# A change to a kernel

A Trainium2 kernel in raw Bass. Each change is traced through the code before it is run; then its result is given, and at the end why.

## The inputs

From the reference program:

~~~python
kernel_name = 'mk_sandwich_d2_jaxref_r8_80c9d9'
~~~

The reference program's inputs, by name, type and shape:

~~~text
L0_attn_x: float32 [4, 1024, 128]
L0_attn_w_q: float32 [128, 1024]
L0_attn_w_k: float32 [128, 1024]
L0_attn_w_v: float32 [128, 1024]
L0_attn_w_u: float32 [1024, 128]
L0_attn_b_u: float32 [128]
L0_ffn_gate_w: float32 [128, 8]
L0_ffn_gate_b: float32 [8]
L0_ffn_rw1: float32 [8, 128, 256]
L0_ffn_rb1: float32 [8, 256]
L0_ffn_rw2: float32 [8, 128, 256]
L0_ffn_rb2: float32 [8, 256]
L0_ffn_rw3: float32 [8, 256, 128]
L0_ffn_rb3: float32 [8, 128]
L0_ffn_sw1: float32 [2, 128, 256]
L0_ffn_sb1: float32 [2, 256]
L0_ffn_sw2: float32 [2, 128, 256]
L0_ffn_sb2: float32 [2, 256]
L0_ffn_sw3: float32 [2, 256, 128]
L0_ffn_sb3: float32 [2, 128]
L1_attn_norm1_w: float32 [128]
L1_attn_norm2_w: float32 [128]
L1_attn_g_wq: float32 [128, 128]
L1_attn_g_kv_down: float32 [128, 32]
L1_attn_g_k_up: float32 [32, 32]
L1_attn_g_v_up: float32 [32, 32]
L1_attn_g_wo: float32 [128, 128]
L1_attn_l_wq: float32 [128, 128]
L1_attn_l_wk: float32 [128, 32]
L1_attn_l_wv: float32 [128, 32]
L1_attn_l_wo: float32 [128, 128]
L1_ffn_norm_gamma: float32 [128]
L1_ffn_slot_norm_gamma: float32 [128]
L1_ffn_slot_embeds: float32 [8, 64, 128]
L1_ffn_w1: float32 [8, 128, 512]
L1_ffn_b1: float32 [8, 512]
L1_ffn_w2: float32 [8, 512, 128]
L1_ffn_b2: float32 [8, 128]
~~~

## The kernel

This version passes the check below. Parts that the changes do not touch are left out, as marked.

~~~python
import numpy as np
import concourse.bass as bass
from concourse import mybir
from contextlib import ExitStack
F32 = mybir.dt.float32
F32R = mybir.dt.float32r
BF16 = mybir.dt.bfloat16
U32 = mybir.dt.uint32
I32 = mybir.dt.int32
ALU = mybir.AluOpType
ACT = mybir.ActivationFunctionType
AX = mybir.AxisListType
ds = bass.ds
P = 128
BATCH, SEQ, D = 4, 1024, 128
NB = SEQ // P
NBLK = BATCH * NB
HALF = 512
LN_EPS = 1e-5
class Chain:
    def __init__(self, eng, sem, base=0):
        self.eng, self.sem, self.base, self.n = eng, sem, base, 0
    def did(self, ins):
        ins.then_inc(self.sem, 1)
        self.n += 1
    def settle(self):
        self.eng.wait_ge(self.sem, self.base + self.n)
def split_passes(hi_lo_a, hi_lo_b):
    (ah, al), (bh, bl) = hi_lo_a, hi_lo_b
    return [(ah, bh), (ah, bl), (al, bh)]
NORM_STEPS = 2 * NB + 5
def layernorm_parts(dve, chain, x_of, out_of, t, count, half=0.5):
    def statistics(blks):
        for blk in blks:
            chain.did(dve.bn_stats(t.stats[:, blk, :], x_of(blk)))
    def variance():
        chain.settle()
        mean_e, sq_e, mean_o, sq_o = (t.stats[:, :, c] for c in (1, 2, 4, 5))
        chain.did(dve.scalar_tensor_tensor(t.square[:], sq_e, D * LN_EPS, sq_o, ALU.add, ALU.add))
        chain.did(dve.tensor_tensor(t.gap[:], mean_e, mean_o, ALU.subtract))
        chain.did(dve.tensor_tensor(t.twice[:], mean_e, mean_o, ALU.add))
        chain.settle()
        chain.did(dve.scalar_tensor_tensor(t.gap[:], t.gap[:], 0.25, t.gap[:], ALU.mult, ALU.mult))
        chain.did(dve.tensor_scalar(t.mean[:], t.twice[:], half, None, ALU.mult))
        chain.settle()
        dve.scalar_tensor_tensor(t.var[:], t.square[:], 1.0 / D, t.gap[:], ALU.mult, ALU.add).then_inc(t.var_ready, 1)
    def normalize(blks):
        dve.wait_ge(t.rstd_ready, count + 1)
        for blk in blks:
            chain.did(dve.tensor_scalar(out_of(blk), x_of(blk), t.mean[:, blk:blk + 1], t.rstd[:, blk:blk + 1],
                                        ALU.subtract, ALU.mult))
    quarters = [range(blk, blk + 2) for blk in range(0, NB, 2)]
    return [*(lambda q=q: statistics(q) for q in quarters), variance,
            *(lambda q=q: normalize(q) for q in (range(0, 4), range(4, NB))), chain.settle]
def layernorm(*args):
    for part in layernorm_parts(*args):
        part()
def inverse_root(pool, t, minus_half, count):
    pool.wait_ge(t.var_ready, count + 1)
    pool.tensor_tensor(t.rstd[:], t.var[:], minus_half, ALU.pow).then_inc(t.rstd_ready, 1)
class NormTiles:
    def __init__(self, ctx, nc, name):
        sb = lambda n, shape: ctx.enter_context(nc.sbuf_tensor(f"{name}_{n}", shape, F32))
        sem = lambda n: ctx.enter_context(nc.semaphore(f"{name}_{n}"))
        self.stats = sb("stats", [P, NB, 6])
        self.square, self.gap, self.twice, self.mean, self.var, self.rstd = (
            sb(n, [P, NB]) for n in ("square", "gap", "twice", "mean", "var", "rstd"))
        self.var_ready, self.rstd_ready, self.chain = sem("var_ready"), sem("rstd_ready"), sem("chain")
A_HEADS, A_HD = 16, 64
PAIRS = A_HEADS // 2
ALL_PAIRS = BATCH * PAIRS
HALVES = 2 * BATCH
KEYS_SCALE = 1.0 / A_HD
A_UNITS = [[(0, 0, 0, 512)], [(1, 0, 128, 384)], [(2, 0, 256, 256), (3, 256, 384, 128)],
           *([(j, 0, 0, 512)] for j in range(5)), [(5, 0, 128, 384)], [(6, 0, 256, 256), (7, 256, 384, 128)]]
UNITS_A_PAIR = len(A_UNITS)
FIRST_OF_CHUNK, LAST_OF_CHUNK = (0, 3), (2, 9)
chunk_of = lambda u: 0 if u < 3 else 1
width_of = lambda u: sum(w for _, _, _, w in A_UNITS[u])
diagonals = lambda u: [off for j, off, _, _ in A_UNITS[u] if j // 4 == chunk_of(u)]
CUTS_UP_TO = [sum(len(diagonals(v)) for v in range(u + 1)) for u in range(UNITS_A_PAIR)]
ADD_HALVES = 7
adds_of = lambda u: 2 if u == ADD_HALVES else len(A_UNITS[u])
ADDS_UP_TO = [sum(adds_of(v) for v in range(u + 1) if v not in FIRST_OF_CHUNK) for u in range(UNITS_A_PAIR)]
CUTS, ADDS = CUTS_UP_TO[-1], ADDS_UP_TO[-1]
IN_RING = [u for u in range(UNITS_A_PAIR) if u not in FIRST_OF_CHUNK]
RING = 4
MAX_UNITS = [[(0, 0, 0, 128), (1, 128, 0, 256)], [(2, 0, 0, 384)], [(3, 0, 0, 512)], [(4, 0, 0, 512)],
             [(5, 0, 0, 512)], [(4, 0, 512, 128), (5, 128, 512, 256)], [(6, 0, 0, 512)], [(6, 0, 512, 384)],
             [(7, 0, 0, 512)], [(7, 0, 512, 512)]]
MAXES = len(MAX_UNITS)
PARTIAL = (3, 4, 6, 8)
MAXES_EARLY = {0: (0, 7), 3: (1, 0), 6: (1, 3), 7: (1, 4), 8: (1, 5), 9: (1, 6)}
MAXES_LATE = {0: (0, 8), 1: (0, 9), 3: (1, 1), 4: (1, 2)}
PROJECTIONS = {0: 0, 1: 1, 3: 2, 4: 3}
INVERSES = {2: 0, 5: 1}
FINISHING = {1: {6: (0, 1), 7: (1, 2), 8: (2, 4), 9: (4, 5)}, 2: {8: (5, 6), 9: (6, 7)}}
NORMALIZING = {2: {6: (0, 2), 7: (2, 4)}, 3: {2: (4, 5)}}
BLOCKS_FINISHED, BLOCKS_NORMALIZED = {6: 0, 7: 4}, {6: 0, 8: 4}
OUT_SLOTS = PAIRS + 1
def values_of_slot(n, s):
    half = n // 4 + 1
    if n < 0:
        groups = {5: (0, 1, 2), 6: (3, 4), 7: (5,), 8: (6,), 9: (7,)}
        return [(0, blk) for blk in groups.get(s, ())]
    if half >= HALVES or s not in (2, 5):
        return []
    return [(half, n % 4 * 2 + s // 5)]
def outputs_of_slot(n, s):
    blocks = {6: (0,), 7: (1,), 8: (2,), 9: (3,)}
    return [(n // PAIRS - 1, t) for t in blocks.get(s, ())] if n >= PAIRS and n % PAIRS == 0 else []
def inputs_of_slot(n, s):
    return [(n // PAIRS + 1, s // 9)] if n % PAIRS == 3 and n // PAIRS + 1 < BATCH and s in (7, 9) else []
def maxima_of_slot(n, table, s):
    if s not in table:
        return []
    ahead, k = table[s]
    return [(n + ahead, k)] if 0 <= n + ahead < ALL_PAIRS else []
def attention_layer0(nc, g):
    with ExitStack() as ctx:
        def sb(name, shape, dt=F32):
            return ctx.enter_context(nc.sbuf_tensor("a_" + name, shape, dt))
        def pb(name, shape):
            return ctx.enter_context(nc.psum_tensor("a_" + name, shape, F32))
        def sem(name):
            sems.append(nc.alloc_semaphore(name="a_" + name))
            return sems[-1]
        sems = []
        w_hl = sb("w_hl", [P, 6, D * 8], F32R)
        w_u = sb("w_u", [P, PAIRS, D])
        b_u = sb("b_u", [P, D])
        x_norm = sb("x_norm", [P, NB, D])
        y = x_norm
        xT_hi = [sb(f"xT_hi{i}", [P, SEQ], F32R) for i in range(2)]
        xT_lo = [sb(f"xT_lo{i}", [P, SEQ], F32R) for i in range(2)]
        q_hi = [sb(f"q_hi{i}", [P, SEQ], F32R) for i in range(2)]
        q_lo = [sb(f"q_lo{i}", [P, SEQ], F32R) for i in range(2)]
        k_hi = [sb(f"k_hi{i}", [P, SEQ], F32R) for i in range(2)]
        k_lo = [sb(f"k_lo{i}", [P, SEQ], F32R) for i in range(2)]
        v_half = [sb(f"v{i}", [P, NB, HALF]) for i in range(2)]
        first = [sb(f"first{c}", [P, 2, HALF]) for c in range(2)]
        ring = [sb(f"ring{i}", [P, 2, HALF]) for i in range(RING)]
        outT = sb("outT", [P, OUT_SLOTS, SEQ])
        row_inv = [sb(f"row_inv{c}", [P, HALF]) for c in range(2)]
        largest = sb("largest", [P, NB, 2])
        part_max = sb("part_max", [P, NB, 2])
        masked = [sb(f"masked{i}", [P, 2, (256, HALF)[i]], BF16) for i in range(2)]
        spread = sb("spread", [P, 4, P], F32R)
        shift = [sb(f"shift{c}", [P, HALF], F32R) for c in range(2)]
        minus_one = sb("minus_one", [P, P], F32R)
        ident_r = sb("ident_r", [P, P], F32R)
        ones = sb("ones", [P, A_HD])
        norm = NormTiles(ctx, nc, "a_norm")
        st_ps = [pb(f"st{i}", [P, 2, HALF]) for i in range(2)]
        mx_ps = pb("mx", [P, 2, HALF])
        o_ps = pb("o_ps", [P, HALF])
        p_ps = pb("p_ps", [P, HALF])
        offset = norm.gap
# ... lines 159 to 174 left out
        rows_of = lambda h: slice(h * A_HD, (h + 1) * A_HD)
# ... lines 176 to 179 left out
        with nc.Block() as block:
# ... lines 181 to 198 left out
            def _(pool):
# ... lines 200 to 206 left out
                inverse_root(pool, norm, g.minus_half[:, 0:NB], 0)
            @block.vector
            def _(dve):
                dve.wait_ge(first_x_loaded, 16)
                layernorm(dve, Chain(dve, norm.chain), lambda blk: g.x[:, blk, :], lambda blk: x_norm[:, blk, :], norm, 0)
# ... lines 212 to 216 left out
        with nc.Block() as block:
            @block.gpsimd
            def _(pool):
# ... lines 220 to 225 left out
                def add_up(n, u, part=None):
                    c = chunk_of(u)
                    total = first[c]
                    before = n * ADDS + ADDS_UP_TO[u] - adds_of(u)
                    if part is None:
                        pieces = [(slice(0, 2), off, q, w) for _, off, q, w in A_UNITS[u]]
                    else:
                        before += part
                        pieces = [(slice(part, part + 1), off, q, w) for _, off, q, w in A_UNITS[u]]
                    for i, (h, off, q, w) in enumerate(pieces):
# ... lines 236 to 240 left out
                        pool.tensor_tensor(total[:, h, q:q + w], total[:, h, q:q + w], probs_of(n, u)[:, h, off:off + w],
# ... lines 242 to 247 left out
                def root_and_offset(count):
                    if count % 2 == 0:
                        pool.wait_ge(x_normed, count)
                    elif count > 1:
                        pool.wait_ge(y_normed, count - 1)
                    inverse_root(pool, norm, g.minus_half[:, 0:NB], count)
                    pool.wait_ge(norm.rstd_ready, count + 1)
                    pool.tensor_tensor(offset[:], norm.mean[:], norm.rstd[:], ALU.mult).then_inc(offset_ready, 1)
# ... lines 256 to 280 left out
                inverse_root(pool, norm, g.minus_half[:, 0:NB], normed)
                assert normed == 2 * BATCH - 1
            @block.tensor
            def _(pe):
                shared = [None]
                def take_shared(user, count):
                    if shared[0]:
                        pe.wait_ge(*shared[0])
                    shared[0] = (user, count)
                def project(m, k):
# ... lines 291 to 294 left out
                    cols = slice(half * HALF, (half + 1) * HALF)
# ... lines 296 to 300 left out
                def project_values(half, blk):
# ... lines 302 to 304 left out
                    toks, cols = slice(blk * P, (blk + 1) * P), slice(half % 2 * HALF, (half % 2 + 1) * HALF)
# ... lines 306 to 309 left out
                def turn_input(b, c):
# ... lines 311 to 313 left out
                    else:
                        pe.wait_ge(norm.chain, NORM_STEPS)
# ... lines 316 to 359 left out
                def score(n, u):
# ... lines 361 to 369 left out
                    for j, off, first_q, w in A_UNITS[u]:
                        keys = slice(j * P, (j + 1) * P)
                        in_chunk = slice(first_q, first_q + w)
                        cols = slice(c * HALF + first_q, c * HALF + first_q + w)
# ... lines 374 to 380 left out
                def weigh(n, u):
# ... lines 382 to 388 left out
                    for j, off, first_q, w in A_UNITS[u]:
                        for h in range(2):
                            head = (n % 4 * 2 + h) * A_HD
                            last = pe.matmul(o_ps[rows_of(h), first_q:first_q + w],
                                             v_half[n // 4 % 2][:, j, head:head + A_HD],
                                             probs_of(n, u)[:, h, off:off + w], start=j == 0, stop=True,
                                             skip_group_check=True)
# ... lines 396 to 428 left out
            def _(act):
# ... lines 430 to 462 left out
                def normalize_blocks(out, x, done, root, start):
                    act.wait_ge(offset_ready, root)
                    for blk in range(start, start + 4):
                        last = act.activation(out[:, blk, :], x[:, blk, :], ACT.Identity, scale=norm.rstd[:, blk:blk + 1],
# ... lines 467 to 491 left out
                        if n % PAIRS == 2 and n > PAIRS and s in BLOCKS_FINISHED:
                            normalize_blocks(y, y, y_normed, 2 * (n // PAIRS), BLOCKS_FINISHED[s])
                        if n % PAIRS == 3 and n // PAIRS + 1 < BATCH and s in BLOCKS_NORMALIZED:
                            b = n // PAIRS + 1
                            if b > 1:
                                act.wait_ge(residual_done, 2 * (b - 1))
                            normalize_blocks(x_norm, g.x[:, b * NB:(b + 1) * NB, :], x_normed, 2 * b - 1,
                                             BLOCKS_NORMALIZED[s])
                        for b, c in inputs_of_slot(n, s):
                            keep_input(b, c)
            @block.vector
            def _(dve):
                def low_projection(m, k):
                    half, qk = k // 2, 1 - k % 2
                    cols = slice(half * HALF, (half + 1) * HALF)
                    dve.wait_ge(qk_hi_done, 4 * m + k + 1)
                    if qk:
                        ins = dve.scalar_tensor_tensor(k_lo[m % 2][:, cols], p_ps[:], KEYS_SCALE,
                                                       k_hi[m % 2][:, cols].bitcast(F32), ALU.mult, ALU.subtract)
                    else:
                        ins = dve.tensor_tensor(q_lo[m % 2][:, cols], p_ps[:], q_hi[m % 2][:, cols].bitcast(F32),
                                                ALU.subtract)
                    ins.then_inc(qk_lo_done, 1)
                def low_input(b, c):
                    cols = slice(c * HALF, (c + 1) * HALF)
                    dve.wait_ge(xT_hi_done, 2 * b + c + 1)
                    dve.tensor_tensor(xT_lo[b % 2][:, cols], p_ps[:], xT_hi[b % 2][:, cols].bitcast(F32),
                                      ALU.subtract).then_inc(xT_lo_done, 1)
                def read_maxima(m, k):
                    dve.wait_ge(maxed, m * MAXES + k + 1)
                    if k in PARTIAL:
                        i = MAX_UNITS[k][0][0]
                        last = dve.tensor_reduce(part_max[:, i, :], mx_ps[:], AX.X, ALU.max)
                    else:
                        for part, (i, off, key, w) in enumerate(reversed(MAX_UNITS[k])):
                            if i >= 4:
                                dve.wait_ge(max_read, m * MAXES + {4: 4, 5: 5, 6: 7, 7: 9}[i])
                            for h in range(2):
                                so_far = part_max[:, i, h:h + 1] if i >= 4 else -3e38
                                last = dve.tensor_tensor_reduce(masked[1 - part][:, h, 0:w], mx_ps[:, h, off:off + w],
                                                                g.mask_wide[:, HALF - w:HALF], 1.0, so_far, ALU.add,
                                                                ALU.max, largest[:, i, h:h + 1])
                    last.then_inc(max_read, 1)
                def spread_maxima(m, c):
                    dve.wait_ge(max_read, m * MAXES + (3 if c == 0 else MAXES))
                    if 2 * m + c:
                        dve.wait_ge(turned, 2 * m + c)
                    out = spread[:].rearrange("p t (h n) -> p t h n", h=2)[:, :, :, 0]
                    found = largest[:, 4 * c:4 * c + 4, :].unsqueeze(3)
                    dve.tensor_reduce(out, found, AX.X, ALU.max).then_inc(max_ready, 1)
                def invert_sums(n, c):
                    dve.wait_ge(sums_kept, 2 * n + c + 1)
                    dve.reciprocal(row_inv[c][:], row_inv[c][:]).then_inc(inv_ready, 1)
                def add_bias(b, t):
                    dve.wait_ge(y_done, 4 * b + t + 1)
                    dve.tensor_tensor(y[:, 2 * t:2 * t + 2, :], p_ps[:, 0:2 * P].rearrange("p (t n) -> p t n", t=2),
                                      b_u[:].unsqueeze(1).to_broadcast([P, 2, D]), ALU.add).then_inc(y_kept, 1)
                chain = Chain(dve, norm.chain, NORM_STEPS)
                def normalized(b):
                    parts = layernorm_parts(dve, chain, lambda blk: g.x[:, b * NB + blk, :], None, norm, None, -0.5)[:5]
                    first_part = parts[0]
                    def when_loaded():
                        dve.wait_ge(x_loaded, 3 * 16)
                        first_part()
                    return [when_loaded] + parts[1:]
                def finished(b):
                    y_of = lambda blk: y[:, blk, :]
                    half = NB // 2
                    def residual(part):
                        blks = slice(part * half, (part + 1) * half)
                        x_part = g.x[:, b * NB + part * half:b * NB + (part + 1) * half, :]
                        dve.wait_ge(y_normed, 2 * b + part + 1)
                        dve.tensor_tensor(x_part, x_part, y[:, blks, :], ALU.add).then_inc(residual_done, 1)
                    parts = layernorm_parts(dve, chain, y_of, y_of, norm, None, -0.5)[:5]
                    first_part = parts[0]
                    def when_kept():
                        dve.wait_ge(y_kept, 4 * b + 4)
                        first_part()
                    return [when_kept] + parts[1:] + [lambda part=part: residual(part) for part in range(2)]
                def finished_last(b, count):
                    y_of = lambda blk: y[:, blk, :]
                    x_all = g.x[:, b * NB:(b + 1) * NB, :]
                    dve.wait_ge(y_kept, 4 * b + 4)
                    layernorm(dve, chain, y_of, y_of, norm, count)
                    chain.did(dve.tensor_tensor(x_all, x_all, y[:], ALU.add))
                    chain.settle()
                finishing = {b: finished(b) for b in range(BATCH - 1)}
                normalizing = {b: normalized(b) for b in range(1, BATCH)}
                def pieces_of_slot(n, s):
                    b, pair = divmod(n, PAIRS)
                    pieces = []
                    if n > 0 and b >= 1 and s in FINISHING.get(pair, {}):
                        start, stop = FINISHING[pair][s]
                        pieces += finishing[b - 1][start:stop]
                    if n > 0 and b + 1 < BATCH and s in NORMALIZING.get(pair, {}):
                        start, stop = NORMALIZING[pair][s]
                        pieces += normalizing[b + 1][start:stop]
                    return pieces
                for c in range(2):
                    low_input(0, c)
                for n in range(-1, ALL_PAIRS + 1):
                    running, m = 0 <= n < ALL_PAIRS, n + 1
                    for s in range(UNITS_A_PAIR):
                        for of, k in maxima_of_slot(n, MAXES_EARLY, s):
                            read_maxima(of, k)
                        for of, k in maxima_of_slot(n, MAXES_LATE, s):
                            read_maxima(of, k)
                        if running and s == 1:
                            spread_maxima(n, 1)
                        if m < ALL_PAIRS and s == 4:
                            spread_maxima(m, 0)
                        if m < ALL_PAIRS and s in PROJECTIONS:
                            low_projection(m, PROJECTIONS[s])
                        for b, c in inputs_of_slot(n, s):
                            low_input(b, c)
                        for b, t in outputs_of_slot(n, s):
                            add_bias(b, t)
                        if s in INVERSES and 0 <= n - 1 < ALL_PAIRS:
                            invert_sums(n - 1, INVERSES[s])
                        for piece in pieces_of_slot(n, s):
                            piece()
                finished_last(BATCH - 1, 2 * BATCH - 1)
        nc.clear_and_free_semaphores(sems)
        nc.all_engine_barrier()
E_ROUTED, E_SHARED = 8, 2
EXPERTS = E_ROUTED + E_SHARED
HID = 256
HB = HID // P
TOP = 8
HEADS, KV, HD = 16, 4, 8
GQ = HEADS // KV
LAT = 32
RMS_EPS = 1e-6
M_ORDER = [*range(E_ROUTED, EXPERTS), *range(E_ROUTED)]
# ... lines 626 to 639 left out
        both = lambda n, shape: [sb(f"{n}{i}", shape) for i in range(2)]
# ... lines 641 to 663 left out
def mixture_layer0(nc, g):
    with ExitStack() as ctx:
        def sb(name, shape, dt=F32):
            return ctx.enter_context(nc.sbuf_tensor("m_" + name, shape, dt))
        def sem(name):
            return ctx.enter_context(nc.semaphore("m_" + name))
# ... lines 670 to 681 left out
        norm = NormTiles(ctx, nc, "m_norm")
# ... lines 683 to 711 left out
        blocks_of = lambda b, c: slice(b * NB + c * 4, b * NB + c * 4 + 4)
        cols_of = lambda b, c: slice(b * SEQ + c * HALF, b * SEQ + (c + 1) * HALF)
# ... lines 714 to 717 left out
        with nc.Block() as block:
# ... lines 719 to 739 left out
            def _(pool):
# ... lines 741 to 745 left out
                inverse_root(pool, norm, g.minus_half[:, 0:NB], 0)
# ... lines 747 to 750 left out
                for s in range(M_UNITS + 1):
# ... lines 752 to 758 left out
                    if s < M_UNITS and (i == RESIDUAL_ROOT_AT and s >= M_WINDOW
                                        or i == NEXT_ROOT_AT):
                        inverse_root(pool, norm, g.minus_half[:, 0:NB], roots)
# ... lines 762 to 767 left out
            def _(pe):
                def turn_input(b, c):
# ... lines 770 to 773 left out
                    pe.wait_ge(norm.chain, normed_by(b, c))
# ... lines 775 to 777 left out
                def logits(b):
# ... lines 779 to 781 left out
                    for t in range(NB):
                        cols = slice((b * NB + t) * P, (b * NB + t + 1) * P)
                        todo = split_passes((xT_hi[:, cols], xT_lo[:, cols]), (gate_hl[:, 0, :], gate_hl[:, 1, :]))
                        for n, (a, r) in enumerate(todo):
                            last = pe.matmul(aux[:, t * E_ROUTED:(t + 1) * E_ROUTED], a, r, start=t == 0 and n == 0,
                                             stop=n == 2, skip_group_check=True)
# ... lines 788 to 818 left out
                def lower(u):
# ... lines 820 to 826 left out
                    for h in range(HB):
                        pe.wait_ge(glu_done, 2 * u + h + 1)
                        for t in range(4):
                            last = pe.matmul(down[u % 2][:, t * P:(t + 1) * P], glu[u % 2][h][:, t * P:(t + 1) * P],
                                             w3[:, e, h, :], start=h == 0 and t == 0, stop=h == HB - 1,
                                             skip_group_check=True)
# ... lines 833 to 903 left out
            def _(dve):
                chain, own = Chain(dve, norm.chain), Chain(dve, gate_chain)
# ... lines 906 to 913 left out
                def norm_of(b):
                    x_of = lambda blk: g.x[:, b * NB + blk, :]
                    norms[0] += 1
                    return layernorm_parts(dve, chain, x_of, lambda blk: x_norm[:, blk, :], norm, norms[0] - 1)
# ... lines 918 to 923 left out
                def norms_of_attention():
                    norms[0] += 1
                    x_of, out_of = lambda blk: g.x[:, blk, :], lambda blk: g.hidden[:, blk, :]
                    first = g.hidden[:, 0:NB, :]
                    def square():
                        chain.settle()
# ... lines 930 to 935 left out
                    def scale():
                        dve.wait_ge(root_ready, 1)
                        own.did(dve.tensor_tensor(g.normed[:], first, rms_root[:].unsqueeze(2).to_broadcast([P, NB, D]),
                                                  ALU.mult))
                    return layernorm_parts(dve, chain, x_of, out_of, norm, norms[0] - 1)[:-1] + [square, sum_up, scale]
                def residual(b):
                    y_of = lambda blk: acc[:, b * NB + blk, :]
                    last = (b + 1) * M_WINDOW - 1
                    norms[0] += 1
                    def add():
                        chain.settle()
                        batch = g.x[:, b * NB:(b + 1) * NB, :]
                        chain.did(dve.tensor_tensor(batch, batch, acc[:, b * NB:(b + 1) * NB, :], ALU.add))
                        chain.settle()
                    parts = layernorm_parts(dve, chain, y_of, y_of, norm, norms[0] - 1)[:-1] + [add]
                    def first():
                        dve.wait_ge(added, M_ADDED[last - 1])
                        parts[0]()
                    def third():
                        dve.wait_ge(added, M_ADDED[last])
                        parts[2]()
                    return [first, parts[1], third] + parts[3:]
# ... lines 958 to 961 left out
                def keep_logits(b):
                    dve.wait_ge(lg_done, b + 1)
                    dve.tensor_tensor(lg[:], aux[:, 0:NB * E_ROUTED].rearrange("p (t e) -> p t e", t=NB),
                                      gate_b[:].unsqueeze(1).to_broadcast([P, NB, E_ROUTED]), ALU.add).then_inc(lg_kept, 1)
                def largest_two(b):
# ... lines 967 to 971 left out
                    own.did(dve.tensor_tensor(diff[:, :, 0:E_ROUTED], lg[:],
                                              largest.to_broadcast([P, NB, E_ROUTED]), ALU.subtract))
                    dve.tensor_tensor(diff[:, :, E_ROUTED:], top[:, :, 1:2], largest, ALU.subtract).then_inc(gexp_ready, 1)
                def places_of_two(b):
# ... lines 976 to 980 left out
                    for j in range(2):
                        own.did(dve.tensor_tensor(hot[j][:], iota[:].unsqueeze(1).to_broadcast([P, NB, E_ROUTED]),
                                                  idx_f[:, :, j:j + 1].to_broadcast([P, NB, E_ROUTED]), ALU.is_equal))
                def gates_of(b):
# ... lines 985 to 991 left out
                    for j in range(2):
                        own.did(dve.tensor_tensor(hot[j][:], hot[j][:],
                                                  weight[:, :, j:j + 1].to_broadcast([P, NB, E_ROUTED]), ALU.mult))
# ... lines 995 to 1004 left out
                def weigh(u):
# ... lines 1006 to 1013 left out
                    dve.tensor_tensor(part[u % 2][:] if p else sums_of(b, c), as_blocks(down[u % 2]),
                                      gates[:, blocks_of(b, c), expert_of_unit(u)].unsqueeze(2).to_broadcast([P, 4, D]),
# ... lines 1016 to 1064 left out
QK = (HEADS + KV) * HD
SLOT = 32
REPS = SLOT // HD
# ... lines 1068 to 1080 left out
def units_of(r, kb):
    units = []
    for a, e in [(kb * P, min(kb * P + LOCAL_W, SEQ))] if is_local(r) else query_cols(r, kb):
        at_once = 2 if 2 * (e - a) <= HALF else 1
        units += [(j, at_once, a, e) for j in range(0, 2, at_once)]
# ... lines 1086 to 1115 left out
READS_DVE = [k + 1 - count for k, count in enumerate(READS_ACT)]
# ... lines 1117 to 1164 left out
def layer1_attention(nc, g):
    with ExitStack() as ctx:
        def sb(name, shape, dt=F32):
            return ctx.enter_context(nc.sbuf_tensor("g_" + name, shape, dt))
        def sem(name):
            return ctx.enter_context(nc.semaphore("g_" + name))
        norm1 = NormTiles(ctx, nc, "norm1")
        both = lambda name, shape, dt=F32: [sb(f"{name}{i}", shape, dt) for i in range(2)]
# ... lines 1173 to 1182 left out
        values = both("values", [P, NB, KV, SLOT])
# ... lines 1184 to 1190 left out
        s_ps = [ctx.enter_context(nc.psum_tensor(f"g_s_ps{i}", [P, SEQ], F32)) for i in range(2)]
        o_ps = ctx.enter_context(nc.psum_tensor("g_o_ps", [P, SEQ], F32))
        x_ps = [ctx.enter_context(nc.psum_tensor(f"g_x_ps{i}", [P, HALF], F32)) for i in range(2)]
        zeroed, chain = sem("zeroed"), sem("chain")
# ... lines 1195 to 1203 left out
        parts = [part[i // 2][:, i % 2 * NB * QK // 2:(i % 2 + 1) * NB * QK // 2].rearrange("p (t h n) -> p t h n", t=NB, h=heads)
# ... lines 1205 to 1207 left out
        spread = lambda t: t[:].unsqueeze(2).to_broadcast([P, NB, heads, HD // 2])
# ... lines 1209 to 1215 left out
        cols_of = lambda half: slice(half * HALF, (half + 1) * HALF)
# ... lines 1217 to 1228 left out
        with nc.Block() as block:
            @block.sync
            def _(sp):
                for half in range(2):
                    x_read(sp, "input", ROUNDS - 1, 0, half)
                sp.wait_ge(norm1.chain, NORMS_TO_SECOND_RESIDUAL)
                g.soft.load(sp, g, soft_loaded)
            @block.gpsimd
            def _(pool):
# ... lines 1238 to 1250 left out
                def rotate(x):
                    for half in range(2):
                        x_read(pool, "project", x, 1, half)
                    for i in range(2):
                        pool.tensor_tensor(parts[2 + i], (even, odd)[i], spread((sin, cos)[i][is_local(x)]),
                                           ALU.mult).then_inc(half_rot, 1)
                def add_rotation(x):
                    pool.wait_ge(half_rot, 2 * (x + 1))
                    pool.wait_ge(qk_var, x + 1)
                    pool.tensor_tensor(t_odd, parts[2], parts[3], ALU.add).then_inc(rotated, 1)
# ... lines 1261 to 1295 left out
            def _(pe):
# ... lines 1297 to 1315 left out
                def project(k, x, quarter):
# ... lines 1317 to 1319 left out
                    for i in range(2):
                        blk = quarter * 2 + i
                        out = x_ps[k % 2][:, i * 256:i * 256 + 192]
                        rows = slice(blk * P, (blk + 1) * P)
                        if is_local(x):
                            last = pe.matmul(out, normedT[:, rows], w_in[1][:], start=True, stop=True)
                        else:
                            pe.matmul(out[:, 0:D], normedT[:, rows], w_in[0][:, 0:D], start=True, stop=True)
                            last = pe.matmul(out[:, D:], latT[:, rows], w_up[:], start=True, stop=True)
                    last.then_inc(x_filled, 1)
                def turn_back(k, x, h, half):
                    pe.wait_ge(o_kept, (x * KV + h) * 2 + half + 1)
                    turn(k, lambda t: outT[h % 2][:, half * HALF + t * P:half * HALF + (t + 1) * P])
                def turn_att(k, x, half):
                    x_read(pe, "back", x, KV - 1, half)
                    turn(k, lambda t: att[:, half * NB // 2 + t, :])
                def project_out(k, x, half):
                    x_read(pe, "att", x, 0, half)
                    for i in range(NB // 2):
                        last = pe.matmul(x_ps[k % 2][:, i * P:(i + 1) * P],
                                         attT[:, half * HALF + i * P:half * HALF + (i + 1) * P], w_o[is_local(x)][:],
                                         start=True, stop=True)
                    last.then_inc(x_filled, 1)
                def fill_banks(r, n):
                    for k in uses_at(r, n):
                        _, _, what, x, i, half = USES[k]
                        bank_free(k)
                        if what == "heads":
                            turn_heads(k, x, i, half)
                        elif what == "input":
                            turn_input(k, x, half)
                        elif what == "latent":
                            project_latent(k, x, half)
                        elif what == "project":
                            project(k, x, 2 * i + half)
                        elif what == "back":
                            turn_back(k, x, i, half)
                        elif what == "att":
                            turn_att(k, x, half)
                        else:
                            project_out(k, x, half)
                def score(r, n, unit):
                    s, kb = n // NB, key_block(r, n)
                    u = units_before(r, n) + unit
                    if n % (2 * NB) == 0 and unit == 0:
                        x_read(pe, "heads", r, 2, 1)
                    if n % (2 * NB) == NB and unit == 0:
                        x_read(pe, "heads", r, 4, 1)
                    if u >= 2:
                        pe.wait_ge(exp_done, u - 1)
                    j, at_once, a, e = units_of(r, kb)[unit]
                    j += s % 2 * 2
                    for i in range(2):
                        rows = slice(i * 2 * SLOT, (i + 1) * 2 * SLOT)
                        out = s_ps[u % 2][:, i * HALF:i * HALF + at_once * (e - a)]
                        last = pe.matmul(out, kT[r % 2][s // 2][rows, kb * P:(kb + 1) * P], qT[r % 2][rows, j:j + at_once, a:e],
                                         start=True, stop=True, skip_group_check=True)
                    if not is_local(r):
                        last.then_inc(scored, 1)
                def mask_scores(r, n):
                    kb, u = key_block(r, n), units_before(r, n)
                    _, at_once, a, e = units_of(r, kb)[0]
                    for i in range(2):
                        out = s_ps[u % 2][:, i * HALF:i * HALF + at_once * (e - a)]
                        keeps = g.mask_window[:, 0:e - a].unsqueeze(1).to_broadcast([P, at_once, e - a])
                        last = pe.matmul(out.rearrange("p (j n) -> p j n", j=at_once), g.ident_bf[:], keeps, start=False,
                                         stop=True, skip_group_check=True)
                    last.then_inc(scored, 1)
                def weigh(r, n, c):
                    s, kb = n // NB, key_block(r, n)
                    cols = query_cols(r, kb)
                    a, e = cols[c]
                    if is_local(r) or c:
                        pe.wait_ge(exp_done, UNITS_UP_TO[r, n])
                    else:
                        pe.wait_ge(cut, steps_up_to(r, n))
                    first = (kb == 0 and a == 0) or (a == HALF and kb == (3 if is_local(r) else 0))
                    if first and r + s:
                        pe.wait_ge(o_kept, (r * KV + s - 1) * 2 + a // HALF + 1)
                    for place in range(GQ):
                        col = a - kb * P if is_local(r) else a
                        last = pe.matmul(o_ps[place * SLOT:(place + 1) * SLOT, a:e],
                                         values[r % 2][:, kb, head_at(s, place) // GQ, :],
                                         probsT[(r * STEPS + n) % 3][:, place // 2, place % 2, col:col + e - a], start=first,
                                         stop=True, skip_group_check=True)
                    if c == len(cols) - 1:
                        last.then_inc(pv_done, 1)
                def weigh_last_of(r, n):
                    weigh(r, n, 1)
                    weigh(r, n + 1, 0)
                def global_pair(r, n):
                    units = [(m, unit) for m in (n, n + 1) for unit in range(len(units_of(r, key_block(r, m))))]
                    for i in (0, 1):
                        score(r, *units[i])
                    if r or n:
                        weigh_last_of(*((r, n - 2) if n else (r - 1, STEPS - 2)))
                    for i in (2, 3):
                        score(r, *units[i])
                    fill_banks(r, n)
                    fill_banks(r, n + 1)
                    score(r, *units[4])
                    weigh(r, n, 0)
                def weigh_all(r, n):
                    for c in range(len(query_cols(r, key_block(r, n)))):
                        weigh(r, n, c)
                def local_pair(r, n):
                    score(r, n, 0)
                    score(r, n + 1, 0)
                    mask_scores(r, n)
                    mask_scores(r, n + 1)
                    late_r, late_n = (r, n - 2) if n else (r - 1, STEPS - 2)
                    if is_local(late_r):
                        weigh_all(late_r, late_n)
                        weigh_all(late_r, late_n + 1)
                    else:
                        weigh_last_of(late_r, late_n)
                    fill_banks(r, n)
                    fill_banks(r, n + 1)
                for n in range(STEPS):
                    fill_banks(-1, n)
                for r in range(BATCH):
                    for n in range(0, STEPS, 2):
                        global_pair(r, n)
                for r in range(BATCH, ROUNDS):
                    for n in range(0, STEPS, 2):
                        local_pair(r, n)
# ... lines 1446 to 1450 left out
            def _(act):
                def read_bank(k):
# ... lines 1453 to 1466 left out
                    else:
                        blks = slice(i * NB // 2 + half * 2, i * NB // 2 + half * 2 + 2)
# ... lines 1469 to 1478 left out
                def exponents(r, n):
                    step, kb = r * STEPS + n, key_block(r, n)
                    for unit, (j, at_once, a, e) in enumerate(units_of(r, kb)):
# ... lines 1482 to 1486 left out
                        out = probsT[step % 3][:, :, j:j + at_once, col:col + e - a]
                        src = s_ps[u % 2][:].rearrange("p (k n) -> p k n", k=2)[:, :, 0:at_once * (e - a)]
                        act.activation(out, src.rearrange("p k (j n) -> p k j n", j=at_once), ACT.Exp,
# ... lines 1490 to 1508 left out
            def _(dve):
                own, norm_chain = Chain(dve, chain), Chain(dve, norm1.chain)
                def read_bank(k):
# ... lines 1512 to 1525 left out
                    elif what == "project":
                        blks = slice(i * NB // 2 + half * 2, i * NB // 2 + half * 2 + 2)
# ... lines 1528 to 1531 left out
                    elif what == "back":
                        back = src[:].rearrange("p (t j s) -> p t j s", t=NB // 2, j=GQ)
                        blks = slice(half * NB // 2, (half + 1) * NB // 2)
                        own.did(dve.reciprocal(inv[:, blks, :], back[:, :, :, HD]))
                        own.settle()
                        for two in range(2):
                            head = head_at(i, 2 * two) * HD
                            last = dve.tensor_tensor(
                                att[:, blks, head:head + 2 * HD].rearrange("p t (j d) -> p t j d", j=2),
                                back[:, :, 2 * two:2 * two + 2, 0:HD],
                                inv[:, blks, 2 * two:2 * two + 2].unsqueeze(3).to_broadcast([P, NB // 2, 2, HD]), ALU.mult)
# ... lines 1543 to 1561 left out
                def scale_input(x):
                    dve.wait_ge(rs_ready, x)
                    dve.tensor_tensor(normed[:], hidden_of(x), rs_h[:].unsqueeze(2).to_broadcast([P, NB, D]),
                                      ALU.mult).then_inc(normed_ready, 1)
                def rotate(x, i):
                    for half in range(2):
                        x_read(dve, "project", x, 1, half)
                    own.did(dve.tensor_tensor(parts[i], (even, odd)[i], spread((cos, sin)[i][is_local(x)]), ALU.mult))
                def square_heads():
                    own.did(dve.tensor_tensor(squares[:], qk[:], qk[:], ALU.mult))
                def sum_heads():
# ... lines 1573 to 1576 left out
                    own.did(dve.tensor_tensor(t_even, parts[0], parts[1], ALU.subtract))
# ... lines 1578 to 1587 left out
                def scale_heads(x):
# ... lines 1589 to 1591 left out
                    dve.tensor_tensor(by_head, by_head, rs[:].unsqueeze(2).to_broadcast([P, NB * heads, HD]),
# ... lines 1593 to 1603 left out
                def first_norm(x):
                    return layernorm_parts(dve, norm_chain, lambda blk: g.x[:, x * NB + blk, :],
                                           lambda blk: g.hidden[:, x * NB + blk, :], norm1, NORM_COUNT[x])
                def residual(x, count):
                    y_of = lambda blk: g.hidden[:, batch_of(x) * NB + blk, :]
# ... lines 1609 to 1612 left out
                    return layernorm_parts(dve, norm_chain, y_of, y_of, norm1, count)[:-1] + [add]
                def norm_for_mixture():
                    t, root = g.soft, float(D) ** 0.5
                    def statistics(blks):
                        norm_chain.settle()
                        for blk in blks:
                            own.did(dve.bn_stats(t.stats[:, blk, :], g.x[:, blk, :]))
# ... lines 1620 to 1642 left out
                    return [lambda: statistics(range(0, 4)), lambda: statistics(range(4, NB)),
# ... lines 1644 to 1726 left out
def soft_mixture(nc, g, out):
    with ExitStack() as ctx:
        def sb(name, shape, dt=F32):
            return ctx.enter_context(nc.sbuf_tensor("s_" + name, shape, dt))
        def sem(name):
            return ctx.enter_context(nc.semaphore("s_" + name))
        both = lambda name, shape, dt=F32: [sb(f"{name}{i}", shape, dt) for i in range(2)]
# ... lines 1734 to 1742 left out
        norm = NormTiles(ctx, nc, "s_norm")
        minus_max, sums = sb("minus_max", [P, UNITS_A + 2 * UNITS_B]), sb("sums", [P, UNITS_A + 2 * UNITS_B])
# ... lines 1745 to 1759 left out
        weights_loaded, chain = sem("weights_loaded"), sem("chain")
# ... lines 1761 to 1774 left out
        blocks_of = lambda half: slice(half * NB // 2, (half + 1) * NB // 2)
        x_of = lambda b: g.x[:, b * NB:(b + 1) * NB, :]
        with nc.Block() as block:
            @block.sync
            def _(sp):
# ... lines 1780 to 1787 left out
                for b in range(BATCH):
                    for half in range(2):
                        sp.wait_ge(x_done, 2 * b + half + 1)
                        sp.dma_start(out[b, half * HALF:(half + 1) * HALF].rearrange("(t p) n -> p t n", p=P),
                                     x_of(b)[:, blocks_of(half), :]).then_inc(stored, 16)
                sp.wait_ge(stored, 2 * BATCH * 16)
            @block.gpsimd
            def _(pool):
                def inverse_norm(count):
                    pool.wait_ge(inner_ready, count + 1)
                    pool.tensor_tensor(factor, inner, g.minus_half[:, 0:NB], ALU.pow).then_inc(factor_ready, 1)
                inverse_norm(0)
                inverse_root(pool, norm, g.minus_half[:, 0:NB], 0)
                for count in range(1, NORMS):
                    inverse_norm(count)
# ... lines 1803 to 1928 left out
            def _(act):
                def normalize(b):
                    act.wait_ge(offset_ready, b)
                    for t in range(NB):
                        last = act.activation(xn[b % 2][:, t, :], x_of(b)[:, t, :], ACT.Identity, scale=factor[:, t:t + 1],
# ... lines 1934 to 1941 left out
                def exponentials(i):
# ... lines 1943 to 1947 left out
                    for p in range(pieces):
                        cols = slice(p * SEQ // pieces, (p + 1) * SEQ // pieces)
# ... lines 1950 to 2006 left out
            def _(dve):
                own = Chain(dve, chain)
                def statistics(source, blks):
                    for t in blks:
                        own.did(dve.bn_stats(stats[:, t, :], source(t)))
# ... lines 2012 to 2014 left out
                def low_input(b):
                    for half in range(2):
                        k = T_USE_AT["input", b, half]
                        cols = slice(half * HALF, (half + 1) * HALF)
# ... lines 2019 to 2051 left out
                def norm_of_mixed(b):
                    for half in range(2):
                        dve.wait_ge(mix_done, 2 * b + half + 1)
                        statistics(lambda t: mix[b % 2][:, t, :], range(half * NB // 2, (half + 1) * NB // 2))
# ... lines 2056 to 2069 left out
                def finish(b):
                    for half in range(2):
                        dve.wait_ge(y_normed, 2 * b + half + 1)
                        x_half = x_of(b)[:, blocks_of(half), :]
                        dve.tensor_tensor(x_half, x_half, mixed[b % 2][:, blocks_of(half), :], ALU.add).then_inc(x_done, 1)
                def last_residual():
                    blocks = lambda blk: g.hidden[:, NBLK - NB + blk, :]
                    norm_chain = Chain(dve, norm.chain)
                    def add():
                        norm_chain.settle()
                        own.did(dve.tensor_tensor(x_of(BATCH - 1), x_of(BATCH - 1), g.hidden[:, NBLK - NB:NBLK, :], ALU.add))
                        own.settle()
                    return layernorm_parts(dve, norm_chain, blocks, blocks, norm, 0)[:-1] + [add]
                input_of = lambda b: lambda t: x_of(b)[:, t, :]
# ... lines 2084 to 2087 left out
                for i in range(ALL_UNITS + LAG):
# ... lines 2089 to 2098 left out
                    if b + 1 < BATCH:
                        if u < 2:
                            statistics(input_of(b + 1), range(u * NB // 2, (u + 1) * NB // 2))
# ... lines 2102 to 2116 left out
def constants():
# ... lines 2118 to 2123 left out
    return {
# ... lines 2125 to 2128 left out
        "c_rows_of": np.stack([i // SLOT % 2 == c for c in range(2)], axis=1).astype(np.float32),
# ... lines 2130 to 2135 left out
def build(nc, aps, out):
    g = Shared()
    g.inputs = aps
    with ExitStack() as ctx:
        def sb(name, shape, dt=F32):
            return ctx.enter_context(nc.sbuf_tensor(name, shape, dt))
        g.x = sb("x", [P, NBLK, D])
        g.ident = sb("ident", [P, P])
        g.ident_bf = sb("ident_bf", [P, P], BF16)
        g.minus_half = sb("minus_half", [P, NB])
        g.mask_kq = sb("mask_kq", [P, P], BF16)
        g.mask_window = sb("mask_window", [P, LOCAL_W], BF16)
# ... lines 2148 to 2151 left out
        with nc.Block() as block:
# ... lines 2153 to 2163 left out
            def _(dve):
                dve.wait_ge(const_loaded, 4 * 16)
                dve.tensor_copy(g.ident_bf[:], g.ident[:])
                dve.tensor_copy(g.mask_kq[:], staged[0][:, 0:P])
                dve.tensor_copy(g.mask_window[:], staged[1][:])
# ... lines 2169 to 2190 left out
~~~

## The check

Each version is built for the chip and then run in the instruction-level simulator with its race detector on. The run must end, and the outputs must be finite and agree with the reference within bounds. A version can fail by a data race, a semaphore race, a deadlock, NaN or inf, wrong values, a read of memory that it has not written, or a refusal by the build. The simulator fills memory that was never written with NaN and refuses most reads of bytes that still belong to an earlier tile.

## Change 1, to the kernel above

~~~diff
--- before.py
+++ after.py
@@ -1379,11 +1379,13 @@
                 def mask_scores(r, n):
                     kb, u = key_block(r, n), units_before(r, n)
                     _, at_once, a, e = units_of(r, kb)[0]
-                    for i in range(2):
-                        out = s_ps[u % 2][:, i * HALF:i * HALF + at_once * (e - a)]
-                        keeps = g.mask_window[:, 0:e - a].unsqueeze(1).to_broadcast([P, at_once, e - a])
-                        last = pe.matmul(out.rearrange("p (j n) -> p j n", j=at_once), g.ident_bf[:], keeps, start=False,
-                                         stop=True, skip_group_check=True)
+                    for i in range(4):
+                        rows = slice(i % 2 * 2 * SLOT, (i % 2 + 1) * 2 * SLOT)
+                        bank = (i + i // 2) % 2
+                        out = s_ps[u % 2][:, bank * HALF:bank * HALF + at_once * (e - a)]
+                        keeps = g.mask_window[rows, 0:e - a].unsqueeze(1).to_broadcast([2 * SLOT, at_once, e - a])
+                        last = pe.matmul(out.rearrange("p (j n) -> p j n", j=at_once), g.ident_bf[rows, :], keeps,
+                                         start=False, stop=True, skip_group_check=True)
                     last.then_inc(scored, 1)
                 def weigh(r, n, c):
                     s, kb = n // NB, key_block(r, n)
~~~

### Trace

1. The diff has one hunk, in `mask_scores` on the tensor queue.
   - The loop goes from two trips to four.
   - `rows` is new: 64 partitions, taken from `i % 2`. `bank` is new: `(i + i // 2) % 2`.
   - `out` now takes its bank of `s_ps[u % 2]` from `bank`.
   - `keeps` and the stationary `g.ident_bf` are cut to `rows`, so K falls from 128 to 64.
   - The increment of `scored` stays on the last matmul.

2. The four trips, with SLOT = 32:
   - i=0: rows 0–63, bank 0.
   - i=1: rows 64–127, bank 1.
   - i=2: rows 0–63, bank (2+1)%2 = 1.
   - i=3: rows 64–127, bank (3+1)%2 = 0.

   Bank 0 gets rows 0–63 and then 64–127. Bank 1 gets 64–127 and then 0–63. Each half reaches each bank exactly once.

3. Is the sum still the mask? `g.ident_bf[rows, :]` is [64, 128], so M = 128. Its product with `g.mask_window[rows, …]` is the mask on output partitions `rows` and zero on the other 64. Two such terms make the full mask in each bank. In exact accumulation the values match the old ones, so arithmetic does not produce F.

4. Are the operands legal? Both are bf16, both start at the same partition (0 or 64), both have 64 partitions, and the broadcast's first count is 2 * SLOT = 64. The output width is unchanged: `at_once` is 2 only if `2 * (e - a) <= HALF`, so it stays within one bank. `g.ident_bf` and `g.mask_window` are written over all partitions by `dve.tensor_copy` in `build`, under the same names. Nothing unwritten is read.

5. Does accumulation still start from written bits? `score` writes `out` with `start=True`, on all 128 output partitions and the same `at_once * (e - a)` columns of each bank. All four mask matmuls use `start=False` and so add. No bits are cleared between them.

6. Is the count on `scored` kept? For a local round `score` does not increment, and `mask_scores` increments once, on i=3. The Trainium skill's TensorE page states that matmuls start and end in program order, so i=3 also covers i=2 in bank 1 for the reader. One increment per unit remains, so no waiter starves and the semaphore has no new writer.

7. Do two row tiles meet in one bank? Rows 0–63 and rows 64–127 are different row groups, and matmuls in different row groups run concurrently, only nanoseconds apart in start. Program order of starts and ends does not separate them. The Trainium skill's PSUM page says different row tiles may not access one bank at the same time, that software must synchronise them, and that such writes to one bank × quadrant raise the collision error or silently give wrong sums.

8. Adjacent pairs, taking the first local pair, `score(r,0,0)`, `score(r,1,0)`, `mask_scores(r,0)`:
   - The scores put rows 0–63 in bank 0 and rows 64–127 in bank 1 of each tensor. The pairs use separate banks.
   - `mask_scores(r,0)` i=0 and i=1 use banks 0 and 1, the same row-to-bank map. This closes.
   - i=1 (rows 64–127, bank 1) and i=2 (rows 0–63, bank 1) share bank 1, all four output quadrants and the same columns. i=2 needs only row group 0, which i=0 held and which frees just before i=1 ends. Nothing printed between them is a wait or a full-array matmul.
   - i=2 and i=3 use banks 1 and 0. This closes.

9. Does anything else hold i=2 back? Its weights are `g.ident_bf[0:64]`, a load into a row group different from that of i=1, so that load may overlap i=1. No semaphore is taken inside the loop. The old loop used K = 128, so each mask matmul held every row group and this overlap could not arise. The suspicion stays open as a real unordered pair.

10. The middle and last trips: for every n in a local round the same four trips occur, with only `u % 2` and `e - a` changing. The move from `mask_scores(r, n)` i=3 to `mask_scores(r, n+1)` i=0 crosses to the other `s_ps` tensor, so it adds nothing. The later `weigh` matmuls have K = 128 and write `o_ps`.

11. Weighing: values, bits, operand legality and the semaphore count all close. The one fault is i=1 and i=2 in every call: two row tiles accumulating into bank 1 of `s_ps[u % 2]` with no ordering across row tiles. That is a PSUM bank conflict, first met in the first local round. The remaining doubt is whether the race detector follows row tiles or treats the tensor queue as fully ordered; if the latter, the values agree and the version passes. The forecast is a data race.

Verdict before the run: it fails with a data race (chance of passing: 36 in 100).

### Result

The version failed with a data race.

~~~text
PsumBankConflict: PSUM bank conflict (core 0): PE WRITE(g_s_ps0) and the earlier PE WRITE(g_s_ps0) both use PSUM bank 1, partitions 0-31, and nothing orders them: the earlier instruction is PE instruction #9526 and engine PE is only synchronized with PE instructions through #9516. PSUM collision: two Tensor Engine matmuls from different row tiles (stationary operands at SBUF partitions 64 and 0, tiling mode 64x128) write the same PSUM bank quadrant (partitions 0-127 and 0-127) without ordering. The PE array runs different row tiles of one tiling mode concurrently; on trn2 this is NRT error 1004 (PSUM_COLLISION) at 4 or more fp32 columns per matmul and silently wrong sums at 1-2 columns.
Prior Instruction I-22163 :  PE Matmult out=[dt.float32@g_s_ps0_set+512:[[1024, 128], [1, 320]]] in=[dt.bfloat16@mask_window_set+10240:[[160, 64], [0, 2], [1, 160]], dt.bfloat16@ident_bf_set+8192:[[128, 64], [1, 128]]] start_tensor_calc=False stop_tensor_calc=True tile_size=(64, 128) tile_position=(64, 0) 
Current Instruction I-22164 :  PE Matmult out=[dt.float32@g_s_ps0_set+512:[[1024, 128], [1, 320]]] in=[dt.bfloat16@mask_window_set:[[160, 64], [0, 2], [1, 160]], dt.bfloat16@ident_bf_set:[[128, 64], [1, 128]]] start_tensor_calc=False stop_tensor_calc=True tile_size=(64, 128) tile_position=(0, 0) 
~~~

## Trying a fix

Step 8 found this fault: I-22163 is i=1 (row tile 64) and I-22164 is i=2 (row tile 0), both writing bank 1 of `g_s_ps0`. PE is synchronized only through #9516, before #9526. The repair must supply completion of i=1 before i=2.

~~~diff
--- before.py
+++ after.py
@@ -1193,4 +1193,5 @@
         x_ps = [ctx.enter_context(nc.psum_tensor(f"g_x_ps{i}", [P, HALF], F32)) for i in range(2)]
         zeroed, chain = sem("zeroed"), sem("chain")
+        half_masked = sem("half_masked")
         ss_ready, rs_ready, normed_ready = sem("ss_ready"), sem("rs_ready"), sem("normed_ready")
         half_rot, rotated, qk_var = sem("half_rot"), sem("rotated"), sem("qk_var")
@@ -1381,4 +1382,7 @@
                     _, at_once, a, e = units_of(r, kb)[0]
                     for i in range(4):
+                        if i == 2:
+                            last.then_inc(half_masked, 1)
+                            pe.wait_ge(half_masked, (r - BATCH) * STEPS + n + 1)
                         rows = slice(i % 2 * 2 * SLOT, (i % 2 + 1) * 2 * SLOT)
                         bank = (i + i // 2) % 2
~~~

The wait comes after i=1 completes, and matmuls complete in order, so i=2 and i=3 are ordered after both earlier masks and the scores in their banks. The wait count starts at 1 and grows by one per call from round `BATCH`; each increment follows the previous wait. The new risks are one more semaphore and a left-out reuse of its name. `scored` keeps its count, and the four row-tile matmuls remain. Chance of passing: 91 in 100.

The patched version passed the check.

The pass confirms that one completion wait between the two pairs is enough for the check; the patched version was not run on a chip. It cures the fault and keeps the four half-row matmuls, giving up only the overlap of the second pair with the first. The same wait orders i=3 after i=0 in bank 0. The printed loops make one call for each n of each local round, so the count matches every call if `STEPS` is even; its value is left out. The value of `ROUNDS` does not matter.

## Why change 1 failed

The deciding rule is in the Trainium skill's PSUM page: matmuls from different row tiles must not write one bank and quadrant at once, and software must order them. Queue order is not enough. Before the change each mask matmul used all 128 rows, so no second row tile could run beside it.

A chip would be harmed (not run): at this width the message names NRT error 1004.

The trace in hindsight. The forecast of a data race was right, and steps 7 and 8 decided it. The result settles the doubt left in step 11, since the checker does tell row tiles apart on the tensor queue. Step 10's crossing to the other `s_ps` tensor rests on `units_before`, whose body is left out. Step 8 compared adjacent trips only. The pair i=0 and i=3 in bank 0 was not examined on its own, and neither were the score matmuls against the mask trips of the other row half in the same bank. Step 11 is therefore wrong to call i=1 and i=2 the one fault: i=0 and i=3 are also different row tiles writing one bank, with no wait between them. The wait in the patched version orders these as well.

To carry over. When a matmul is split along its contraction rows into tiles that accumulate into one output, check whether any two matmuls from different row tiles of one tiling mode write the same PSUM bank and quadrants with no completion wait or explicit drain between them. Matching sums and queue order do not make that safe for row tiles of one tiling mode.
